# A change to a kernel

A Trainium2 kernel in raw Bass. Each change is traced through the code before it is run; then its result is given, and at the end why.

## The kernel

This version passes the check below. Parts that the changes do not touch are left out, as marked.

~~~python
import numpy as np
import concourse.bass as bass
from concourse import mybir
from contextlib import ExitStack
G, J, DIN = 4096, 50, 3
HEADS = 4
F0, F1, F2 = 64, 128, 64
P = 128
GH = 2
STEPS = G // (P * GH)
J_EDGES = 2 * (J - 1) + J
CJ = 4
NCH = (J + CJ - 1) // CJ
NCOL = CJ * P
# ... lines 15 to 34 stand in the diff
def joints(c):
# ... lines 36 to 41 stand in the diff
    ctx = ExitStack()
    with ctx:
        def sb(name, shape, dt=fp32):
            return ctx.enter_context(nc.sbuf_tensor(name, shape, dt))
        def sem(name):
            return ctx.enter_context(nc.semaphore(name))
# ... lines 48 to 51 left out
        X2 = sb("X2", [P, GH, J * P])
        X2f = X2[:].rearrange("p a n -> p (a n)")
        setup_at = [0]
        def setup_const(name, dtype=fp32):
            p, n = A[name].shape
            consts[name] = X2f[0:p, setup_at[0]:setup_at[0] + n].bitcast(dtype)
            setup_at[0] += n
            return consts[name]
        W0T, abd0 = setup_const("W0T"), setup_const("abd0")
        raw0 = setup_const("raw0")
        W1T, R1T, abd1, W1 = setup_const("W1T"), setup_const("R1T"), setup_const("abd1"), const("W1")
        W2T, R2T, abd2, W2 = setup_const("W2T"), setup_const("R2T"), setup_const("abd2"), const("W2")
# ... lines 64 to 70 stand in the diff
        wq1, wq2, mw1, mw2, wout = (const(n) for n in ("wq1", "wq2", "mw1", "mw2", "wout"))
        rw, w1, w2, b2 = const("rw"), const("w1"), const("w2"), const("b2")
# ... lines 73 to 77 left out
            return vec[:, VEC[name]:VEC[name] + 1]
# ... lines 79 to 94 stand in the diff
        N4 = GH * JP * HEADS
        NS = GH * (JP + 2) * 8
        R = sb("R", [P, 2 * NS + 6 * N4])
        DX = R[:, 0:2 * NCOL].rearrange("p (a n) -> p a n", a=2)
        DR = R[:, 2 * NCOL:6 * NCOL].rearrange("p (g a n) -> p g a n", g=GH, a=2)
        TA = R[:, 6 * NCOL:8 * NCOL].rearrange("p (a n) -> p a n", a=2)
        S = R[:, 0:NS].rearrange("p (a j r) -> p a j r", a=GH, r=8)
# ... lines 102 to 105 left out
        Pt = sb("Pt", [P, 4 * CJ, 2, 3, JS * HEADS], bf16)
# ... lines 107 to 113 stand in the diff
        S2 = X1[:, 4 * NCOL:4 * NCOL + NS].rearrange("p (a j r) -> p a j r", a=GH, r=8)
        S0 = X1[:, 4 * NCOL + NS:t0].rearrange("p (a j r) -> p a j r", a=GH, r=8)
# ... lines 116 to 122 left out
        TB = sb("TB", [P, NCOL])
        def edge_scores(l):
# ... lines 125 to 133 stand in the diff
        HOT_D = SQ[0:EH, 0, 2 * J:2 * J + 2 * JP].rearrange("e (t j) -> e t j", t=2)
        CN = R[:, 2 * NCOL:2 * NCOL + J * JP // 2].bitcast(bf16).rearrange("p (j i) -> p j i", j=J)
# ... lines 136 to 141 left out
        HG = SQ[:, 0, 0:2 * P].rearrange("p (g n) -> p g n", g=GH)
# ... lines 143 to 149 stand in the diff
        RG = DX[:, 1, 0:CJ * RR // 2].bitcast(bf16).rearrange("p (q k n) -> p q k n", q=CJ, k=3)
        RP = sb("RP", [RR, NCOL], bf16)
# ... lines 152 to 169 left out
        tix = sb("tix", [P, 4, 8], u32)
# ... lines 171 to 180 stand in the diff
        seeded = sem("seeded")
# ... lines 182 to 184 left out
        sr_sb = sem("sr_sb")
        s_ps = sem("s_ps")
# ... lines 187 to 193 left out
        y_pad = sem("y_pad")
# ... lines 195 to 200 left out
        t_ok = sem("t_ok")
        z_ps = sem("z_ps")
        zs_ok = sem("zs_ok")
        sq_ok = sem("sq_ok")
        v_ps = sem("v_ps")
        vw_sb = sem("vw_sb")
# ... lines 207 to 210 left out
        r_ps = sem("r_ps")
        u_ok = sem("u_ok")
        x_ok = sem("x_ok")
# ... lines 214 to 248 left out
        en_ok = sem("en_ok")
        hot_ok = sem("hot_ok")
        cn_ps = sem("cn_ps")
        flag_ok = sem("flag_ok")
# ... lines 253 to 263 left out
        def _(sp):
# ... lines 265 to 270 left out
            def step(s, chain):
                sp.wait_ge(y_ok, s + 2)
                for gh in range(GH):
                    sp.dma_start(X0[:, gh, :, :], A["x"][s + 1, gh]).then_inc(x0_in, 16)
# ... lines 275 to 277 left out
            sp.wait_ge(flag_ok, 1)
# ... lines 279 to 286 left out
        def _(pool):
# ... lines 288 to 291 left out
            nc.gpsimd.memset(A2[:], 0.0)
# ... lines 293 to 307 stand in the diff
                        pool.wait_ge(d_ps, s * AGG + 1)
                    o = c * NCOL
                    nc.gpsimd.tensor_tensor(DX[:, c % 2, 0:n], X1[:, o + P:o + P + n], X1[:, o:o + n],
# ... lines 311 to 317 stand in the diff
                with pool.Fori(0, STEPS) as s:
# ... lines 319 to 323 left out
        def _(pe):
# ... lines 325 to 332 left out
            mm(bank[1][:, 0:F1], W1T[:], C1[:], start=True, stop=False)
# ... lines 334 to 340 stand in the diff
            pe.wait_ge(hot_ok, 1)
# ... lines 342 to 346 left out
            pe.wait_ge(setup_sb, 2)
            def keep_warm(k, b=bV):
                for _ in range(k):
                    mm(b[:], sel1[:, 0, :], sel1[:, 0:4, :].rearrange("p j f -> p (j f)"), start=True, stop=True)
# ... lines 351 to 398 left out
            def step(s, chain):
                pe.wait_ge(y_ok, s + 2)
                pe.wait_ge(hid_sb, s * E * MT + 1)
# ... lines 402 to 421 stand in the diff
                        keep_warm(32)
                        pe.wait_ge(parts_ok, s * 2 + l)
                        for k in range(4):
                            atp = bA[k // 2][k % 2][:].bitcast(bf16)
                            for t in range(2):
                                for q in range(CJ):
                                    src = Pt[:, k * CJ + q, t, :, :].rearrange("p k n -> p (k n)")
# ... lines 429 to 433 left out
                    def product_d(n):
# ... lines 435 to 437 left out
                        if k > 0:
                            pe.wait_ge(d_sb, s * AGG + k)
# ... lines 440 to 447 left out
                    def spread_alpha(n):
                        c, gh = task(l, n)
                        k, cols = a0 + n, joints(c) * P
                        if k >= 2:
                            pe.wait_ge(t_ok, s * AGG + k)
                        o = (c // JS) * NCOL
                        for sign in range(2):
# ... lines 455 to 457 left out
                            else:
                                for g in range(GH):
                                    last = mm(b[64 * g:64 * g + 64, 0:cols], sel2[:, c % JS, :],
# ... lines 461 to 478 stand in the diff
                            for g in range(GH):
                                mm(z[64 * g:64 * g + 64, 0:cols], WR2[:], X2[:, g, o:o + cols], start=True, stop=False,
                                   skip_group_check=True)
# ... lines 482 to 527 stand in the diff
                        own(n)
# ... lines 529 to 534 left out
                    for n in range(NT[l] + 2):
# ... lines 536 to 541 left out
                        if 1 <= n <= NT[l]:
                            if n - 1 >= early:
# ... lines 544 to 555 stand in the diff
                    for q in range(CJ):
                        last = nc.tensor.transpose(bank[0][:].bitcast(bf16)[0:RR, q * P:q * P + P],
                                                   RG[:, q, :, :].rearrange("p k n -> p (k n)"), identb[:])
# ... lines 559 to 574 stand in the diff
                    last = nc.tensor.transpose(bank[1][:, t * P:t * P + P], Xn[:, t, :], ident[:])
# ... lines 576 to 647 left out
            pe.wait_ge(flag_ok, 1)
# ... lines 649 to 655 left out
        @block.scalar
# ... lines 657 to 667 stand in the diff
                    with act.Fori(0, J) as jp:
                        if l == 1 and again:
                            A_(XJ[:, 0, :], X1[:, bass.ds(jp * P, P)], ACT.Copy).then_inc(g_xj, 1)
                        if l == 2 and again:
                            A_(XJ, X2[:, :, bass.ds(jp * P, P)], ACT.Copy).then_inc(g_xj, 1)
                        act.wait_ge(ge_in, ((s * 3 + l) * 2 + again) * J + jp + 1)
                        A_(GW, GW, ACT.Exp).then_inc(ge_out, 1)
                        if l and again:
# ... lines 676 to 678 left out
                            if l == 1:
                                A_(HG[:, 0, :], bank[6][:, 0:P], ACT.Copy)
                                A_(HG[:, 1, :], bank[7][:, 0:P], ACT.Copy).then_inc(g_at, 1)
                            else:
                                A_(HG[:, 0, :], bank[6][:, 0:P], ACT.Copy).then_inc(g_at, 1)
            def numerators(s, l, F):
                act.wait_ge(f_ok, s * 3 + l + 1)
# ... lines 686 to 709 stand in the diff
                    if l and chain:
                        numerators(s, l, Fb)
                        for k in range(2):
                            act.wait_ge(at_ps, s * 8 + 4 * (l - 1) + k + 1)
                            A_(AT[:, 0, k, :], bA[0][k][0:AR, :].bitcast(bf16), ACT.Copy).then_inc(at_act, 1)
                    if l == 0:
                        for b in range(4):
                            act.wait_ge(yt_ps, s * 4 + b + 1)
                            n = min(4, NCH - 4 * b) * P
                            A_(YT[:, 4 * b * P:4 * b * P + n], bank[4 + b][:, 0:n], ACT.Copy).then_inc(yt_sb, 1)
                    def take_d(n):
                        c, gh = task(l, n)
                        k, cols = a0 + n, joints(c) * P
                        act.wait_ge(d_ps, s * AGG + k + 2)
                        if l == 1:
                            if n >= 2:
                                act.wait_ge(t_ok, s * AGG + k)
                            A_(DR[:, gh, c % 2, 0:cols], bD[:, 0:cols], ACT.Copy).then_inc(d_sb, 1)
                        else:
                            if n >= 3:
                                act.wait_ge(t_ok, s * AGG + k - 1)
                            A_(HS[c % 3][:, 0:cols], bD[:, 0:cols], ACT.Copy).then_inc(d_sb, 1)
                    def square(n):
# ... lines 733 to 751 stand in the diff
                        take_d(0)
                    for n in range(NT[l] + 1):
                        if l == 1 and n < NT[l] and chain:
# ... lines 755 to 769 stand in the diff
                A_(Q1, bank[2][:], ACT.Silu).then_inc(q1_sb, 1)
                act.wait_ge(q2_ps, s + 1)
                A_(QC[:, :, 3:], bank[3][:].rearrange("p (b t) -> p b t", b=GH), ACT.Copy).then_inc(q2_sb, 1)
                act.wait_ge(cv_ok, s + 1)
                A_(QD, QD, ACT.Silu, bias=v("cb")).then_inc(cs_self, 1)
                act.wait_ge(cs_self, s + 1)
                A_(QS, QD, ACT.Square).then_inc(cs_ok, 1)
                for m in range(2):
                    act.wait_ge(mh_ps, s * 2 + m + 1)
                    A_(MH[:, m, :], bank[6 - m][:], ACT.Silu).then_inc(mh_sb, 1)
                act.wait_ge(rt_ps, s + 1)
                A_(RT[:], bank[7][:], ACT.Copy).then_inc(rt_sb, 1)
# ... lines 782 to 784 left out
                A_(XT[:], bank[1][:], ACT.Copy).then_inc(xt_sb, 1)
# ... lines 786 to 788 left out
                for k in range(E * MT):
# ... lines 790 to 796 left out
                    A_(HD[:, e % 2, m, :], bank[4 + k % 4][:], ACT.Gelu,
                       bias=vec[:, FB1 + k:FB1 + k + 1]).then_inc(hid_sb, 1)
# ... lines 799 to 804 left out
            act.wait_ge(flag_ok, 1)
# ... lines 806 to 816 left out
        def _(dve):
            TT, TS, STT = nc.vector.tensor_tensor, nc.vector.tensor_scalar, nc.vector.scalar_tensor_tensor
# ... lines 819 to 823 left out
            nc.vector.tensor_copy(A0b[:].rearrange("p d r -> p (d r)"), bank[0][:, 0:24])
# ... lines 825 to 832 stand in the diff
            nc.vector.tensor_copy(EN, edges).then_inc(en_ok, 1)
# ... lines 834 to 849 left out
            nc.vector.tensor_copy(flag[:], other[:]).then_inc(flag_ok, 1)
            dve.wait_ge(setup_sb, 2)
            def step(s, chain, warm_up=False):
                per_step, first = (LINKS, LINKS_FIRST) if chain else (LINKS_ANY, LINKS_FIRST_ANY)
                links[0] = 0 if warm_up else first
                def link(ins):
                    links[0] += 1
# ... lines 857 to 869 stand in the diff
                        last = fn(lambda k: Pt[:, 0:rows16, t, k, 0:(m1 - m0) * 4],
# ... lines 871 to 965 left out
                def attend_any(s, l):
# ... lines 967 to 982 left out
                    def scores(jp):
                        for gh in range(GH):
                            TT(per_gh(GW, gh), every_joint(Sl[:, gh, jp + 1, 0:4]), order(Sl[:, gh, 1:JP + 1, 4:8]), ALU.add)
                        TS(GK, CN[:, jp, :], 0.0, NEG, ALU.is_equal, ALU.mult)
                        dve.drain()
                        STT(GW, GW, 0.2, GW, ALU.mult, ALU.max)
                        dve.drain()
                        for gh in range(GH):
                            TT(per_gh(GW, gh), per_gh(GW, gh), order(GK.unsqueeze(2).to_broadcast([P, JP, 4])), ALU.add)
                        dve.drain()
# ... lines 993 to 1035 left out
                    def group(jp1, g, fn):
                        gi = s * GROUPS + (0 if l == 1 else GROUPS1) + jp1 * ng + g
                        dve.wait_ge(g_mm, gi + 1)
                        for n in range(4 * g, min(4 * g + 4, nt)):
                            c, gh = task(l, n)
                            cols, o = joints(c) * P, c * NCOL
                            dst = X2[:, gh, o:o + cols] if l == 1 else X1[:, o:o + cols]
# ... lines 1043 to 1053 left out
                    with dve.Fori(0, J) as jp:
# ... lines 1055 to 1063 left out
                        sets(lambda part, al, re: TT(part(2), re, part(1), ALU.subtract), 8, GW, GR).then_inc(g_parts, 1)
# ... lines 1065 to 1080 left out
                if warm_up:
                    for part in range(7):
                        attend_0(s, part)
# ... lines 1084 to 1091 stand in the diff
                            attend_chain(l)
                        else:
                            attend_any(s, l)
                    def neighbours(n):
                        c, gh = task(l, n)
                        k, cols = a0 + n, joints(c) * P
# ... lines 1098 to 1104 stand in the diff
                            return
                        if l == 2:
                            dve.wait_ge(t_ok, s * AGG + k + 1)
                            dve.wait_ge(d_sb, s * AGG + a0 + min(n + 2, NCH))
# ... lines 1109 to 1114 left out
                        else:
# ... lines 1116 to 1122 stand in the diff
                        TT(ta[:, 0:cols], ap[:, 0:cols], DR[:, slot, c % 2, 0:cols], ALU.mult)
                        if c == 0:
                            nc.vector.memset(TB[:, 0:P], 0.0)
                        else:
# ... lines 1127 to 1144 stand in the diff
                    link(TT(vp, rp, RG[:, :, 0, :], ALU.subtract))
# ... lines 1146 to 1153 stand in the diff
                        last = nc.vector.bn_stats(st[:, t, :], src)
# ... lines 1155 to 1163 left out
                def row(k):
# ... lines 1165 to 1262 left out
def _layout(i):
# ... lines 1264 to 1284 left out
    rows0 = np.zeros((16, HEADS, F0 // HEADS), f)
    for h in range(HEADS):
# ... lines 1287 to 1297 stand in the diff
    chain = ((abs(apart) <= 1) & (np.arange(JP) < J)[None]).astype(f)
# ... lines 1299 to 1302 left out
        return np.eye(k, dtype=f) - f(1.0 / k)
    def twin(x):
# ... lines 1305 to 1322 stand in the diff
        for j in range(JS):
# ... lines 1324 to 1326 left out
    cols = [t["bg1"], twice(t["bg2"]), twice(t["g0"]), twice(t["b0"]), t["g1"], t["b1"], twice(t["g2"]), twice(t["b2"]),
            m["conv_q_b"]] + [m["conv_q_w"][:, 0, k] for k in range(4)]
# ... lines 1329 to 1353 left out
~~~

## The check

Each version is built for the chip and then run in the instruction-level simulator with its race detector on. The run must end, and the outputs must be finite and agree with the reference within bounds. A version can fail by a data race, a semaphore race, a deadlock, NaN or inf, wrong values, a read of memory that it has not written, or a refusal by the build. The simulator fills memory that was never written with NaN and refuses most reads of bytes that still belong to an earlier tile.

## Change 1, to the kernel above

~~~diff
--- before.py
+++ after.py
@@ -15,20 +15,26 @@
 JP = NCH * CJ
 JS = 10
 AR = 3 * JS * HEADS
-NT = [NCH, GH * NCH, NCH]
-T0 = [0, NCH, 3 * NCH]
-TASKS = 4 * NCH
-AGG = TASKS - NCH
+NG = (NCH + 3) // 4
+NT0 = 4 * (NG - 1) + J - CJ * CJ * (NG - 1)
+NT = [NT0, GH * NCH, NCH]
+T0 = [0, NT0, NT0 + GH * NCH]
+TASKS = NT0 + 3 * NCH
+AGG = 3 * NCH
+PAIRS = [(n + 1) // 2 for n in NT]
+P0 = [0, PAIRS[0], PAIRS[0] + PAIRS[1]]
+NPAIR = sum(PAIRS)
+BATCHES = [(n + 3) // 4 for n in NT]
+B0 = [0, BATCHES[0], BATCHES[0] + BATCHES[1]]
+NBATCH = sum(BATCHES)
+SQN = 6
 TOK = GH * 2 * P
 E, FF = 8, 512
 MT = FF // P
 HID = 256
 GROUPS1, GROUPS2 = (J + 1) * 7, (J + 1) * 4
 GROUPS = GROUPS1 + GROUPS2
-VR = GH * NCH
-SR = 8 * NCH
-C1S = (NCH + 1) // 2
-SR1 = C1S * GH * 8
+VR = 32
 RR = 3 * VR
 NEG = -3.0e38
 EPS = 1e-5
@@ -36,6 +42,8 @@
     return min(CJ, J - CJ * c)
 def task(l, n):
     return (n // GH, n % GH) if l == 1 else (n, None)
+def task0(n):
+    return n // 4, n % 4, CJ if n < 4 * (NG - 1) else 1
 def build(nc, A, out):
     fp32, bf16, i32, u32 = mybir.dt.float32, mybir.dt.bfloat16, mybir.dt.int32, mybir.dt.uint32
     ALU, ACT = mybir.AluOpType, mybir.ActivationFunctionType
@@ -64,7 +72,7 @@
         C1, C2, ones, ident = (const(n) for n in ("C1", "C2", "ones", "ident"))
         V1, V2 = const("V1"), const("V2")
         sel1f, sel2f = setup_const("sel1"), setup_const("sel2")
-        selr1f, selr2f = setup_const("selr1"), setup_const("selr2")
+        ohf = setup_const("oh")
         vec = const("vec")
         rows = const("rows")
         fpW = const("fpW")
@@ -79,16 +87,15 @@
         edges, iota = setup_const("edges", i32), setup_const("iota")
         chain_counts = setup_const("chain")
         A0b = sb("A0b", [P, DIN, 8])
-        A1 = sb("A1", [P, 2 * SR1 - 16])
-        A2 = sb("A2", [P, 2 * SR - 8])
+        A1 = sb("A1", [P, 16 + 16 + 16])
+        A2 = sb("A2", [P, 24 + 8 + 24])
         WR1 = sb("WR1", [P, F1])
         WR2 = sb("WR2", [P, F2])
-        W0bd = sb("W0bd", [P, CJ, P])
+        W0bd = sb("W0bd", [P, P])
         bgc = sb("bgc", [P, 2])
         sel1 = sb("sel1b", [AR, JS, P], bf16)
         sel2 = sb("sel2b", [AR, JS, F2], bf16)
-        selr1 = sb("selr1b", [RR, GH * NCH, P], bf16)
-        selr2 = sb("selr2b", [RR, NCH, P], bf16)
+        oh = sb("ohb", [RR, VR], bf16)
         identb = sb("identb", [P, P], bf16)
         X0 = sb("X0", [P, GH, J, DIN])
         dX0 = sb("dX0", [P, GH, J + 1, DIN])
@@ -107,7 +114,7 @@
         AT = sb("AT", [AR, 2, GH, 2 * CJ * P], bf16)
         NY = GH * NCH * CJ * 16
         y0 = 2 * MT * TOK + 3 * N4
-        Y = X2f[:, y0:y0 + NY].rearrange("p (c a j r) -> p c a j r", c=NCH, a=GH, r=16)
+        Y = X2f[:, y0:y0 + NY].rearrange("p (x a r) -> p x a r", a=GH, r=16)
         YT = X2f[:, y0 + NY:y0 + NY + NCH * P]
         X1 = sb("X1", [P, (J + 1) * P])
         t0 = 4 * NCOL + 2 * NS
@@ -125,9 +132,9 @@
             at = X2f[:, 2 * MT * TOK:2 * MT * TOK + 3 * N4] if l < 2 else X1[:, 0:3 * N4]
             return at.rearrange("p (k a n) -> p k a n", k=3, a=GH)
         def score_rows(l):
-            at = X2f[0:SR1, 0:2 * NCOL] if l < 2 else X1[0:SR, 4 * NCOL:6 * NCOL]
+            at = X2f[:, 0:2 * NCOL] if l < 2 else X1[:, 4 * NCOL:6 * NCOL]
             return at.rearrange("p (g n) -> p g n", g=2)
-        SQ = sb("SQ", [P, 2, NCOL])
+        SQ = sb("SQ", [P, SQN, NCOL])
         EH = J_EDGES // 2
         EN = SQ[0:EH, 1, 0:4]
         HOT_S = SQ[0:EH, 0, 0:2 * J].rearrange("e (t j) -> e t j", t=2)
@@ -143,7 +150,7 @@
         GY = X1[:, 0:GH * J * 12].rearrange("p (g j r) -> p g j r", g=GH, r=12)
         GT4 = X1[:, GH * J * 12:GH * J * 12 + J * 12].rearrange("p (j h d) -> p j h d", h=HEADS, d=DIN)
         NVR = CJ * VR
-        VW = TA[0:VR, 1, :]
+        VW = TA[:, 1, :]
         VB = TA[:, 0, 0:NVR]
         RV = TB[:, 0:NVR]
         RN = DX[:, 0, 0:NVR]
@@ -171,10 +178,42 @@
         gw = sb("gw", [P, 4, 2])
         gate, tif = LG, PB
         HD = X2f[:, 0:2 * MT * TOK].rearrange("p (a m t) -> p a m t", a=2, m=MT)
-        bank = [ctx.enter_context(nc.psum_tensor(f"bank{i}", [P, NCOL], fp32)) for i in range(8)]
+        banks = ctx.enter_context(nc.psum_tensor("bank", [P, 8, NCOL], fp32))
+        bank = [banks[:, i, :] for i in range(8)]
         bD, bV = bank[0], bank[5]
         bA = [[bank[1], bank[2]], [bank[6], bank[7]]]
         bZ = [bank[3], bank[4]]
+        bZ0 = [bank[3], bank[4], bank[6], bank[7]]
+        bR = [banks[:, 1:3, :], banks[:, 6:8, :]]
+        def score_view(l, b, gh, h):
+            if l == 1:
+                t = bank[6 + b].rearrange("p (c j i g r) -> p i c j g r", c=CJ, j=CJ, i=2, g=GH)
+            else:
+                t = bank[6 + b].rearrange("p (j c g i r) -> p c i j g r", j=CJ, c=2, g=GH, i=4)
+            return t[:, h, :, :, gh, :]
+        def joint_view(l, b, gh, h):
+            x = S[:, gh, 1 + 32 * b:33 + 32 * b if b == 0 else 49, :]
+            if l == 1:
+                return x[:, 16 * h:16 * h + 16, :].rearrange("p (c j) r -> p c j r", j=CJ)
+            return x.rearrange("p (i c j) r -> p c i j r", c=2, j=CJ)[:, h, :, :, :]
+        X1c = X1[:, 0:(NG - 1) * CJ * NCOL].rearrange("p (c x) -> p c x", x=NCOL)
+        def out0(n):
+            g, j, nc_ = task0(n)
+            if nc_ == 1:
+                return X1[:, (CJ * (NCH - 1) + j) * P:(CJ * (NCH - 1) + j + 1) * P].unsqueeze(1)
+            return X1c[:, CJ * g:CJ * g + CJ, j * P:j * P + P]
+        def pair_out(l, m):
+            if l == 0:
+                g, j, nc_ = task0(2 * m)
+                if nc_ == 1:
+                    o = (CJ * (NCH - 1) + j) * P
+                    return X1[:, o:o + 2 * P]
+                return X1c[:, CJ * g:CJ * g + CJ, j * P:j * P + 2 * P]
+            if l == 1:
+                o = m * NCOL
+                return X2[:, :, o:o + joints(m) * P]
+            o, e = 2 * m * NCOL, min(2 * (m + 1) * NCOL, J * P)
+            return X1[:, o:e]
         c_loaded = sem("c_loaded")
         setup_ps = sem("setup_ps")
         setup_sb = sem("setup_sb")
@@ -293,15 +332,14 @@
             nc.gpsimd.memset(X1[:, J * P:], 0.0)
             nc.gpsimd.memset(QC[:], 0.0).then_inc(seeded, 1)
             pool.wait_ge(seeded, 1)
-            pool.wait_ge(setup_sb, 2)
-            nc.gpsimd.memset(Y[:].rearrange("p c a j r -> p (c a j r)"), 1.0).then_inc(y_pad, 1)
+            pool.wait_ge(flag_ok, 1)
+            nc.gpsimd.memset(Y[:].rearrange("p x a r -> p (x a r)"), 1.0).then_inc(y_pad, 1)
             def step(s, chain):
                 if chain:
                     pool.wait_ge(parts_ok, s * 2 + 1)
                 for c in range(NCH) if chain else ():
                     n = joints(c) * P
-                    last = min(NCH - 1, (CJ * c + joints(c)) // CJ)
-                    pool.wait_ge(x_ok, s * TASKS + last + 1)
+                    pool.wait_ge(x_ok, s * NPAIR + PAIRS[0])
                     if c >= 2:
                         pool.wait_ge(d_ps, s * AGG + GH * (c - 1) + 1)
                     else:
@@ -311,7 +349,7 @@
                                             ALU.subtract).then_inc(dx_ok, 1)
                 pool.wait_ge(fp_ps, s + 1)
                 nc.gpsimd.tensor_tensor(carrier[:, 0:1], mhalf[:], mhalf[:], ALU.add)
-                nc.gpsimd.memset(Y[:].rearrange("p c a j r -> p (c a j r)"), 1.0).then_inc(y_pad, 1)
+                nc.gpsimd.memset(Y[:].rearrange("p x a r -> p (x a r)"), 1.0).then_inc(y_pad, 1)
             pool.wait_ge(flag_ok, 1)
             graph = pool.value_load(flag[0:1, 0:1])
             with pool.If(graph == 0):
@@ -334,7 +372,7 @@
             mm(bank[1][:, 0:F1], R1T[:], C1[:], start=False, stop=True)
             mm(bank[2][:, 0:F2], W2T[:], C2[0:F2, 0:F2], start=True, stop=False)
             mm(bank[2][:, 0:F2], R2T[:], C2[0:F2, 0:F2], start=False, stop=True)
-            for q in range(CJ * GH):
+            for q in range(GH):
                 last = mm(bank[3][:, F0 * q:F0 * q + F0], raw0[:, P * q:P * q + P], C2[0:F0, 0:F0], start=True, stop=True)
             last.then_inc(setup_ps, 1)
             pe.wait_ge(setup_sb, 2)
@@ -402,20 +440,18 @@
                 for b in range(4):
                     for c in range(4 * b, min(4 * b + 4, NCH)):
                         last = nc.tensor.transpose(bank[4 + b][:, (c - 4 * b) * P:(c - 4 * b + 1) * P],
-                                                   Y[:, c, :, :, :].rearrange("p a j r -> p (a j r)"), ident)
+                                                   Y[:, CJ * c:CJ * c + CJ, :, :].rearrange("p x a r -> p (x a r)"), ident)
                     last.then_inc(yt_ps, 1)
                 for l in range(3):
-                    base, a0 = T0[l], T0[l] - NCH
+                    base, a0 = T0[l], T0[l] - NT0
                     if l == 0:
                         pe.wait_ge(yt_sb, s * 4 + 4)
                     else:
                         pe.wait_ge(sr_sb, s * 2 + l)
                         SC = score_rows(l)
-                        nr = SR1 if l == 1 else SR
                         for b in range(2):
                             for q in range(CJ):
-                                last = nc.tensor.transpose(bank[6 + b][:, q * nr:q * nr + nr], SC[:, b, q * P:q * P + P],
-                                                           ident[0:nr, 0:nr])
+                                last = nc.tensor.transpose(bank[6 + b][:, q * P:q * P + P], SC[:, b, q * P:q * P + P], ident)
                         last.then_inc(s_ps, 1)
                     def alpha_parts():
                         pe.wait_ge(exp_ok, s * 3 + l + 1)
@@ -461,18 +497,22 @@
                                               AT[:, sign, g, o:o + cols], start=True, stop=True)
                         last.then_inc(a_ps, 1)
                     def own(n):
+                        k = base + n
+                        if l == 0:
+                            g, j, nc_ = task0(n)
+                            if n >= 4:
+                                pe.wait_ge(sq_ok, s * TASKS + k - 3)
+                            mm(bZ0[n % 4][:, 0:nc_ * P], W0bd[32 * j:32 * j + 32, :],
+                               YT[32 * j:32 * j + 32, CJ * g * P:(CJ * g + nc_) * P],
+                               start=True, stop=True).then_inc(z_ps, 1)
+                            return
                         c, gh = task(l, n)
-                        k, cols = base + n, joints(c) * P
+                        cols = joints(c) * P
                         o = c * NCOL
                         z = bZ[k % 2]
-                        if k >= 2:
-                            pe.wait_ge(zs_ok, s * TASKS + k - 1)
-                            pe.wait_ge(sq_ok, s * TASKS + k - 1)
-                        if l == 0:
-                            for j in range(joints(c)):
-                                last = mm(z[:, j * P:j * P + P], W0bd[:, j, :], YT[:, c * P:c * P + P], start=True, stop=True)
-                            last.then_inc(z_ps, 1)
-                        elif l == 1:
+                        pe.wait_ge(zs_ok, s * TASKS + k - 1)
+                        pe.wait_ge(sq_ok, s * TASKS + k - 1)
+                        if l == 1:
                             mm(z[:, 0:cols], WR1[64 * gh:64 * gh + 64, :], X1[64 * gh:64 * gh + 64, o:o + cols],
                                start=True, stop=False)
                         else:
@@ -482,46 +522,61 @@
                     def plus_neighbours(n):
                         c, gh = task(l, n)
                         k, cols = base + n, joints(c) * P
-                        pe.wait_ge(t_ok, s * AGG + k - NCH + 2)
-                        mm(bZ[k % 2][:, 0:cols], (C1 if l == 1 else C2)[:], TA[:, (k - NCH) % 2, 0:cols],
+                        pe.wait_ge(t_ok, s * AGG + k - NT0 + 2)
+                        mm(bZ[k % 2][:, 0:cols], (C1 if l == 1 else C2)[:], TA[:, (k - NT0) % 2, 0:cols],
                            start=False, stop=True, skip_group_check=(l == 2)).then_inc(z_ps, 1)
-                    def variance(n):
-                        c, gh = task(l, n)
-                        k, cols = base + n, joints(c) * P
-                        pe.wait_ge(sq_ok, s * TASKS + k + 1)
-                        row = c if gh is None else gh * NCH + c
-                        mm(bV[0:VR, 0:cols], (V1 if l == 1 else V2)[:, VR - 1 - row:2 * VR - 1 - row], SQ[:, k % 2, 0:cols],
-                           start=(n == 0), stop=(n == NT[l] - 1), skip_group_check=True).then_inc(v_ps, 1)
-                    def spread_rstd(n):
-                        c, gh = task(l, n)
-                        k, cols = base + n, joints(c) * P
-                        if n >= 4:
-                            pe.wait_ge(u_ok, s * TASKS + k - 3)
-                        sel = selr2[:, c, :] if gh is None else selr1[:, gh * NCH + c, :]
-                        mm(bA[n % 2][n // 2 % 2][:, 0:cols], sel, RP[:, 0:cols], start=True, stop=True)\
-                            .then_inc(r_ps, 1)
-                    def scores(n):
-                        c, gh = task(l, n)
-                        cols, o = joints(c) * P, c * NCOL
-                        pe.wait_ge(x_ok, s * TASKS + base + n + 1)
-                        if l == 0:
-                            w = SR1 - 16 * (c % C1S + 1)
-                            last = mm(bank[3 + c // C1S][0:SR1, 0:cols], A1[:, w:w + SR1], X1[:, o:o + cols],
-                                      start=(c % C1S == 0), stop=(c in (C1S - 1, NCH - 1)), skip_group_check=True)
-                        else:
-                            w = SR - 8 * (c + 1)
-                            last = mm(bank[3 + gh][0:SR, 0:cols], A2[:, w:w + SR], X2[:, gh, o:o + cols],
-                                      start=(c == 0), stop=(c == NCH - 1), skip_group_check=True)
-                        if n == NT[l] - 1:
+                    def width(n):
+                        return task0(n)[2] * P if l == 0 else joints(task(l, n)[0]) * P
+                    def variance(i):
+                        tasks = range(4 * i, min(4 * i + 4, NT[l]))
+                        pe.wait_ge(sq_ok, s * TASKS + base + tasks[-1] + 1)
+                        for n in tasks:
+                            q, cols = n % 4, width(n)
+                            v = V1[:, VR - 1 - i:2 * VR - 1 - i] if l == 1 else V2[:, VR - 2 - 2 * i:2 * VR - 2 - 2 * i]
+                            last = mm(bV[32 * q:32 * q + 32, 0:cols], v, SQ[:, n % SQN, 0:cols],
+                                      start=(i == 0), stop=(n + 4 >= NT[l]), skip_group_check=True)
+                        last.then_inc(v_ps, 1)
+                    def spread_rstd(m):
+                        if m >= 2:
+                            pe.wait_ge(u_ok, s * NPAIR + P0[l] + m - 1)
+                        for n in range(2 * m, min(2 * m + 2, NT[l])):
+                            q, i, cols = n % 4, n // 4, width(n)
+                            b = bR[m % 2][:, n % 2, 0:cols]
+                            if l == 1:
+                                r = VR // 4 * q + i
+                                last = mm(b, oh[:, r:r + 1].to_broadcast([RR, P]), RP[:, 0:cols], start=True, stop=True)
+                            else:
+                                r = VR // 4 * q + 2 * i
+                                for g in range(GH):
+                                    last = mm(b[64 * g:64 * g + 64, :], oh[:, r + g:r + g + 1].to_broadcast([RR, 64]),
+                                              RP[:, 0:cols], start=True, stop=True)
+                        last.then_inc(r_ps, 1)
+                    def scores(i):
+                        pe.wait_ge(x_ok, s * NPAIR + P0[l] + min(2 * i + 2, PAIRS[l]))
+                        slots = 2 if l == 0 else 4
+                        k = i % slots
+                        for n in range(4 * i, min(4 * i + 4, NT[l])):
+                            q, cols = n % 4, width(n)
+                            b = bank[3 + i // slots][32 * q:32 * q + 32, 0:cols]
+                            if l == 0:
+                                b = b.rearrange("p (c t) -> p c t", t=P)
+                                last = mm(b, A1[:, 16 - 16 * k:48 - 16 * k], out0(n), start=(k == 0), stop=(k == slots - 1),
+                                          skip_group_check=True)
+                            else:
+                                c, gh = task(l, n)
+                                o = c * NCOL
+                                last = mm(b, A2[:, 24 - 8 * k:56 - 8 * k], X2[:, gh, o:o + cols], start=(k == 0),
+                                          stop=(k == slots - 1), skip_group_check=True)
+                        if 4 * i + 4 >= NT[l]:
                             last.then_inc(sr_ps, 1)
-                    def projection(n):
-                        pe.wait_ge(x_ok, s * TASKS + base + n + 1)
-                        for j in range(CJ * n, CJ * n + joints(n)):
+                    def projection(m):
+                        pe.wait_ge(x_ok, s * NPAIR + P0[l] + m + 1)
+                        for j in range(2 * CJ * m, min(2 * CJ * (m + 1), J)):
                             for gh in range(GH):
                                 r = slice(64 * gh, 64 * gh + 64)
                                 last = mm(bank[3 + gh][:, 0:P], X1[r, j * P:j * P + P], fpW[r, j * P:j * P + P],
                                           start=(j == 0), stop=(j == J - 1))
-                        if n == NCH - 1:
+                        if m == PAIRS[l] - 1:
                             last.then_inc(fp_ps, 1)
                     early = 2 if l and chain else 0
                     for n in range(early):
@@ -544,12 +599,12 @@
                                 own(n - 1)
                             if l:
                                 plus_neighbours(n - 1)
-                        if n >= 2:
-                            variance(n - 2)
+                        if n >= 2 and ((n - 2) % 4 == 3 or n - 2 == NT[l] - 1):
+                            variance((n - 2) // 4)
                     pe.wait_ge(vw_sb, s * 3 + l + 1)
                     keep_warm(1)
                     for q in range(CJ):
-                        last = nc.tensor.transpose(bank[0][:, q * VR:q * VR + VR], VW[:, q * P:q * P + P], ident[0:VR, 0:VR])
+                        last = nc.tensor.transpose(bank[0][:, q * P:q * P + P], VW[:, q * P:q * P + P], ident)
                     last.then_inc(vt_ps, 1)
                     keep_warm(18)
                     pe.wait_ge(rg_ok, s * 3 + l + 1)
@@ -559,16 +614,15 @@
                     last.then_inc(rg_ps, 1)
                     keep_warm(4)
                     pe.wait_ge(rp_ok, s * 3 + l + 1)
-                    for n in range(NT[l] + 3):
-                        if n < NT[l]:
-                            spread_rstd(n)
-                        if n >= 3:
-                            if n == 3:
-                                keep_warm(5)
-                            if l < 2:
-                                scores(n - 3)
-                            else:
-                                projection(n - 3)
+                    for m in range(PAIRS[l] + 2):
+                        if m < PAIRS[l]:
+                            spread_rstd(m)
+                        if m == 2:
+                            keep_warm(5)
+                        if m >= 2 and l == 2:
+                            projection(m - 2)
+                        if m >= 2 and l < 2 and (m % 2 == 1 or m == PAIRS[l] + 1):
+                            scores((m - 2) // 2)
                 keep_warm(26)
                 pe.wait_ge(h_ok, s + 1)
                 for t in range(4):
@@ -657,11 +711,10 @@
         def _(act):
             A_ = nc.scalar.activation
             act.wait_ge(setup_ps, 1)
-            A_(W0bd[:].rearrange("p j f -> p (j f)"), bank[3][:], ACT.Copy)
+            A_(W0bd[:], bank[3][:, 0:P], ACT.Copy)
             A_(sel1[:].rearrange("p j f -> p (j f)"), sel1f[:], ACT.Copy)
             A_(sel2[:].rearrange("p j f -> p (j f)"), sel2f[:], ACT.Copy)
-            A_(selr1[:].rearrange("p j f -> p (j f)"), selr1f[:], ACT.Copy)
-            A_(selr2[:].rearrange("p j f -> p (j f)"), selr2f[:], ACT.Copy)
+            A_(oh[:], ohf[:], ACT.Copy)
             A_(identb[:], ident[:], ACT.Copy).then_inc(setup_sb, 1)
             def softmax_any(s, l):
                 for again in range(2):
@@ -686,24 +739,16 @@
                 A_(F[:].rearrange("p k n -> p (k n)"), F[:].rearrange("p k n -> p (k n)"), ACT.Exp).then_inc(exp_ok, 1)
             def step(s, chain):
                 for l in range(3):
-                    base, a0 = T0[l], T0[l] - NCH
+                    base, a0 = T0[l], T0[l] - NT0
                     if l:
                         act.wait_ge(sr_ps, s * 2 + l)
                         SC = score_rows(l)
-                        nr = SR1 if l == 1 else SR
-                        A_(SC[:, 0, :], bank[3][0:nr, :], ACT.Copy)
-                        A_(SC[:, 1, :], bank[4][0:nr, :], ACT.Copy).then_inc(sr_sb, 1)
+                        A_(SC[:, 0, :], bank[3][:], ACT.Copy)
+                        A_(SC[:, 1, :], bank[4][:], ACT.Copy).then_inc(sr_sb, 1)
                         act.wait_ge(s_ps, s * 2 + l)
                         for gh in range(GH):
-                            if l == 2:
-                                last = A_(S[:, gh, 1:JP + 1, :].rearrange("p (c q) r -> p q c r", q=CJ),
-                                          bank[6 + gh][:, 0:CJ * SR].rearrange("p (q c r) -> p q c r", q=CJ, r=8), ACT.Copy)
-                            else:
-                                for b, chunks in ((0, C1S), (1, NCH - C1S)):
-                                    j0 = 1 + CJ * C1S * b
-                                    t = bank[6 + b][:, 0:CJ * SR1].rearrange("p (q c g r) -> p q c g r", q=CJ, c=C1S, g=GH)
-                                    last = A_(S[:, gh, j0:j0 + CJ * chunks, :].rearrange("p (c q) r -> p q c r", q=CJ),
-                                              t[:, :, 0:chunks, gh, :], ACT.Copy)
+                            for h in range(2):
+                                last = A_(joint_view(l, 0, gh, h), score_view(l, 0, gh, h), ACT.Copy)
                         last.then_inc(s_sb, 1)
                     if l and not chain:
                         softmax_any(s, l)
@@ -733,19 +778,22 @@
                         c, gh = task(l, n)
                         k, cols = base + n, joints(c) * P
                         act.wait_ge(z_ps, s * TASKS + k + 1)
-                        if k >= 2:
-                            act.wait_ge(v_ps, s * TASKS + k - 1)
-                        bias = bgc[:, l - 1:l] if l else 0.0
+                        if n >= SQN:
+                            act.wait_ge(v_ps, s * NBATCH + B0[l] + (n - SQN) // 4 + 1)
+                        bias = bgc[:, l - 1:l]
                         o = c * NCOL
                         dst = X2[:, gh, o:o + cols] if l == 1 else X1[:, o:o + cols]
                         A_(dst, bZ[k % 2][:, 0:cols], ACT.Identity, bias=bias).then_inc(zs_ok, 1)
-                        A_(SQ[:, k % 2, 0:cols], bZ[k % 2][:, 0:cols], ACT.Square, bias=bias).then_inc(sq_ok, 1)
-                    def gelu(n):
-                        c, gh = task(l, n)
-                        k, cols = base + n, joints(c) * P
-                        o = c * NCOL
-                        act.wait_ge(u_ok, s * TASKS + k + 1)
-                        dst = X2[:, gh, o:o + cols] if l == 1 else X1[:, o:o + cols]
+                        A_(SQ[:, n % SQN, 0:cols], bZ[k % 2][:, 0:cols], ACT.Square, bias=bias).then_inc(sq_ok, 1)
+                    def square_0(n):
+                        cols = task0(n)[2] * P
+                        act.wait_ge(zs_ok, s * TASKS + n + 1)
+                        if n >= SQN:
+                            act.wait_ge(v_ps, s * NBATCH + (n - SQN) // 4 + 1)
+                        A_(SQ[:, n % SQN, 0:cols], bZ0[n % 4][:, 0:cols], ACT.Square).then_inc(sq_ok, 1)
+                    def gelu(m):
+                        act.wait_ge(u_ok, s * NPAIR + P0[l] + m + 1)
+                        dst = pair_out(l, m)
                         A_(dst, dst, ACT.Gelu, bias=v(f"b{l}"), scale=v(f"g{l}"))\
                             .then_inc(x_ok, 1)
                     if l == 2 and chain:
@@ -755,15 +803,17 @@
                             take_d(n)
                         if l == 2 and n + 1 < NT[l] and chain:
                             take_d(n + 1)
-                        if 1 <= n <= NT[l]:
+                        if 1 <= n <= NT[l] and l:
                             square(n - 1)
-                    act.wait_ge(v_ps, s * TASKS + base + NT[l])
-                    A_(VW, bV[0:VR, :], ACT.Copy).then_inc(vw_sb, 1)
+                        if 1 <= n <= NT[l] and l == 0:
+                            square_0(n - 1)
+                    act.wait_ge(v_ps, s * NBATCH + B0[l] + BATCHES[l])
+                    A_(VW, bV[:], ACT.Copy).then_inc(vw_sb, 1)
                     A_(carrier[:, 2:3], mhalf[:], ACT.Gelu)
                     act.wait_ge(rg_ps, s * 3 + l + 1)
                     A_(RP[:], bank[0][0:RR, 0:NCOL // 2].bitcast(bf16), ACT.Copy).then_inc(rp_ok, 1)
-                    for n in range(NT[l]):
-                        gelu(n)
+                    for m in range(PAIRS[l]):
+                        gelu(m)
                 act.wait_ge(xt_ps, s * 2 + 1)
                 A_(XT[:], bank[1][:], ACT.Copy).then_inc(xt_sb, 1)
                 act.wait_ge(q1_ps, s + 1)
@@ -825,8 +875,8 @@
             dve.wait_ge(seeded, 1)
             for gh in range(GH):
                 r = slice(64 * gh, 64 * gh + 64)
-                nc.vector.tensor_copy(A1[r, SR1 - 16 + 8 * gh:SR1 - 8 + 8 * gh], bank[0][r, 32:40])
-            nc.vector.tensor_copy(A2[:, SR - 8:SR], bank[0][:, 40:48])
+                nc.vector.tensor_copy(A1[r, 16 + 8 * gh:24 + 8 * gh], bank[0][r, 32:40])
+            nc.vector.tensor_copy(A2[:, 24:32], bank[0][:, 40:48])
             nc.vector.tensor_copy(bgc[:], bank[0][:, 48:50])
             nc.vector.tensor_copy(WR1[:], bank[1][:, 0:F1])
             nc.vector.tensor_copy(WR2[:], bank[2][:, 0:F2]).then_inc(setup_sb, 1)
@@ -857,13 +907,8 @@
                     ins.then_inc(dve_link, 1)
                     dve.wait_ge(dve_link, s * per_step + links[0])
                 def write_y(gh, heads12):
-                    for c0, c1 in ((0, NCH - 1), (NCH - 1, NCH)):
-                        a, b = CJ * c0, min(CJ * c1, J)
-                        w4 = (b - a) // (c1 - c0)
-                        for r0, src in ((0, heads12[:, a:b, :]), (12, X0[:, gh, a:b, :])):
-                            n = src.shape[2]
-                            last = nc.vector.tensor_copy(Y[:, c0:c1, gh, 0:w4, r0:r0 + n],
-                                                         src.rearrange("p (c j) r -> p c j r", j=w4))
+                    nc.vector.tensor_copy(Y[:, 0:J, gh, 0:12], heads12)
+                    last = nc.vector.tensor_copy(Y[:, 0:J, gh, 12:15], X0[:, gh, :, :])
                     return last
                 def sets(fn, rows16, *tensors):
                     for t, (m0, m1) in enumerate(((0, JS), (JS, NCH))):
@@ -1084,8 +1129,15 @@
                     assert links[0] == first, links[0]
                     return
                 for l in range(3):
-                    base, a0 = T0[l], T0[l] - NCH
+                    base, a0 = T0[l], T0[l] - NT0
                     if l:
+                        dve.wait_ge(s_ps, s * 2 + l)
+                        for gh in range(GH):
+                            for h in range(1 if l == 1 else 2):
+                                t = score_view(l, 1, gh, h)
+                                nc.vector.tensor_copy(joint_view(l, 1, gh, h), t[:, 0:4 if l == 1 else 2, :, :])
+                            t = score_view(l, 1, gh, 1 if l == 1 else 0)
+                            nc.vector.tensor_copy(S[:, gh, 49:J + 1, :], t[:, 0 if l == 1 else 2, 0:J - 48, :])
                         dve.wait_ge(s_sb, s * 2 + l)
                         pad_scores(S)
                         if chain:
@@ -1098,7 +1150,7 @@
                         slot = gh or 0
                         if not chain:
                             if k >= 2:
-                                dve.wait_ge(z_ps, s * TASKS + NCH + k - 1)
+                                dve.wait_ge(z_ps, s * TASKS + NT0 + k - 1)
                             o = c * NCOL
                             dst = X2[:, gh, o:o + cols] if l == 1 else X1[:, o:o + cols]
                             nc.vector.tensor_copy(TA[:, k % 2, 0:cols], dst).then_inc(t_ok, 1)
@@ -1116,7 +1168,7 @@
                             dve.wait_ge(d_sb, s * AGG + k + 1)
                         dve.wait_ge(a_ps, s * AGG + k + 1)
                         if k >= 2:
-                            dve.wait_ge(z_ps, s * TASKS + NCH + k - 1)
+                            dve.wait_ge(z_ps, s * TASKS + NT0 + k - 1)
                         dve.wait_ge(t_ok, s * AGG + k + 1)
                         ap, am = bA[k % 2]
                         ta = TA[:, k % 2, :]
@@ -1127,18 +1179,35 @@
                             TT(TB[:, 0:P], am[:, 0:P], DR[:, slot, (c - 1) % 2, NCOL - P:NCOL], ALU.mult)
                         link(TT(TB[:, P:cols], am[:, P:cols], DR[:, slot, c % 2, 0:cols - P], ALU.mult))
                         TT(ta[:, 0:cols], ta[:, 0:cols], TB[:, 0:cols], ALU.subtract).then_inc(t_ok, 1)
-                    def normalise(n):
-                        c, gh = task(l, n)
-                        k, cols = base + n, joints(c) * P
-                        o = c * NCOL
-                        dve.wait_ge(r_ps, s * TASKS + k + 1)
-                        dst = X2[:, gh, o:o + cols] if l == 1 else X1[:, o:o + cols]
-                        TT(dst, dst, bA[n % 2][n // 2 % 2][:, 0:cols], ALU.mult).then_inc(u_ok, 1)
+                    def take_z0(n):
+                        cols = task0(n)[2] * P
+                        dve.wait_ge(z_ps, s * TASKS + n + 1)
+                        nc.vector.tensor_copy(out0(n), bZ0[n % 4][:, 0:cols].rearrange("p (c t) -> p c t", t=P))\
+                            .then_inc(zs_ok, 1)
+                    def normalise(m):
+                        dve.wait_ge(r_ps, s * NPAIR + P0[l] + m + 1)
+                        dst, b = pair_out(l, m), bR[m % 2]
+                        if l == 0 and task0(2 * m)[2] > 1:
+                            dst = dst.rearrange("p c (j t) -> p c j t", t=P)
+                            b = b.rearrange("p j (c t) -> p c j t", t=P)
+                        elif l == 0:
+                            dst, b = dst.rearrange("p (j t) -> p j t", t=P), b[:, :, 0:P]
+                        elif l == 1:
+                            b = b[:, :, 0:joints(m) * P]
+                        elif 2 * m + 1 < NCH:
+                            dst = dst.rearrange("p (j t) -> p j t", t=NCOL)
+                        else:
+                            b = b[:, 0, 0:joints(2 * m) * P]
+                        TT(dst, dst, b, ALU.mult).then_inc(u_ok, 1)
                     if l:
                         for n in range(NT[l]):
                             neighbours(n)
+                    else:
+                        for n in range(NT[l]):
+                            take_z0(n)
                     dve.wait_ge(vt_ps, s * 3 + l + 1)
-                    link(TS(VB, bank[0][:, 0:NVR], EPS, None, ALU.add))
+                    link(TS(VB.rearrange("p (q a n) -> p q a n", q=CJ, a=4),
+                            bank[0].rearrange("p (q a n) -> p q a n", q=CJ, a=4)[:, :, :, 0:VR // 4], EPS, None, ALU.add))
                     rsqrt(RV, VB, RN)
                     vp, rp = (x.rearrange("p (q n) -> p q n", q=CJ) for x in (VB, RV))
                     link(nc.vector.tensor_copy(RG[:, :, 0, :], rp))
@@ -1146,8 +1215,8 @@
                     link(nc.vector.tensor_copy(RG[:, :, 1, :], vp))
                     TT(RG[:, :, 2, :], vp, RG[:, :, 1, :], ALU.subtract).then_inc(rg_ok, 1)
                     dve.wait_ge(zs_ok, s * TASKS + base + NT[l])
-                    for n in range(NT[l]):
-                        normalise(n)
+                    for m in range(PAIRS[l]):
+                        normalise(m)
                 def stats(srcs):
                     n = len(srcs)
                     for t, src in enumerate(srcs):
@@ -1287,11 +1356,11 @@
         rows0[3 * h:3 * h + 3, h] = t["W0"].reshape(DIN, HEADS, -1)[:, h]
     rows0[12:15] = t["R0"].reshape(DIN, HEADS, -1)
     rows0[15] = t["bg0"].reshape(HEADS, -1)
-    raw = np.zeros((F0, CJ, GH, GH, CJ, 16), f)
+    raw = np.zeros((F0, GH, CJ, GH, 16), f)
     for j in range(CJ):
         for g in range(GH):
-            raw[:, j, g, g, j, :] = rows0.reshape(16, F0).T
-    o["raw0"] = raw.reshape(F0, CJ * GH * P)
+            raw[:, g, j, g, :] = rows0.reshape(16, F0).T
+    o["raw0"] = raw.reshape(F0, GH * P)
     o["edges"] = t["edge_index"].reshape(2, 2, J_EDGES // 2).transpose(2, 0, 1).reshape(J_EDGES // 2, 4)
     o["iota"] = np.broadcast_to(np.arange(JP, dtype=f)[None], (P, JP))
     apart = np.arange(J)[:, None] - np.arange(JP)[None]
@@ -1305,18 +1374,12 @@
         z = np.zeros_like(x)
         return np.block([[x, z], [z, x]])
     o["C1"], o["C2"] = centre(F1), twin(centre(F2))
-    v1, v2 = np.zeros((P, 2 * VR - 1), f), np.zeros((P, 2 * VR - 1), f)
+    v1, v2 = np.zeros((P, 2 * VR - 1), f), np.zeros((P, 2 * VR - 2), f)
     v1[:, VR - 1] = 1.0 / F1
-    v2[:F2, VR - 1] = 1.0 / F2
-    v2[F2:, VR - 1 + NCH] = 1.0 / F2
+    v2[:F2, VR - 2] = 1.0 / F2
+    v2[F2:, VR - 1] = 1.0 / F2
     o["V1"], o["V2"] = v1, v2
-    r1, r2 = np.zeros((RR, GH * NCH, P), f), np.zeros((RR, NCH, P), f)
-    for part in range(3):
-        for c in range(NCH):
-            for g in range(GH):
-                r1[VR * part + g * NCH + c, g * NCH + c] = 1.0
-                r2[VR * part + g * NCH + c, c, F2 * g:F2 * g + F2] = 1.0
-    o["selr1"], o["selr2"] = r1.reshape(RR, -1), r2.reshape(RR, -1)
+    o["oh"] = np.concatenate([np.eye(VR, dtype=f)] * 3)
     o["ones"], o["ident"] = np.ones((P, P), f), np.eye(P, dtype=f)
     for name, width in (("sel1", F1), ("sel2", F2)):
         s = np.zeros((3, JS, HEADS, JS, HEADS, width // HEADS), f)
~~~

### Trace

1. Hunks in order.
   - Constants: NCH=13, JP=52, NG=4, NT0=12+50-48=14, NT=[14,26,13], T0=[0,14,40], TASKS=53, AGG=39, PAIRS=[7,13,7], P0=[0,7,20], NPAIR=27, BATCHES=[4,7,4], B0=[0,4,11], NBATCH=15, VR=32, RR=96.
   - `selr1`, `selr2` become `oh`; A1, A2, W0bd shrink; SQ grows to 6 slots; Y is relabelled; VW takes 128 partitions; `banks` is one PSUM tensor; view helpers are added.
   - Pool: Y memset waits on `flag_ok`; x_ok count changes.
   - PE: own, variance, spread_rstd, scores, projection, transposes. ACT: score copies, square_0, paired gelu. DVE: score copies, write_y, take_z0, paired normalise, VB view. Host layout: raw0, V2, oh.

2. Space. SQ adds 4*2048 = 8192 B. Removed are 6656+3328 B of selectors, 1536 B of W0bd, 640 B of A1 and 576 B of A2. The total shrinks. PSUM is 8*2 KiB, exactly its 16 KiB.

3. Is the early Y memset safe? `flag_ok` implies ACT's setup copies of sel1f, sel2f and ohf from X2f, through PE's wait on `setup_sb`. Y starts at y0 = 4096+3*416 = 5344. The printed constants up to ohf are raw0 256, sel1 1280, sel2 640, oh 32 and several operands about 128 wide, roughly 3000 floats. Y lies above them. Exact widths of W0T and the abd operands are not printed, but about 2300 spare floats remain. DVE reads of later constants precede its `flag_ok`.

4. Layer 0 own. Y transposed puts joint x, half a, row r at partition 32x+16a+r. `raw[:, g, j, g, :]` gives W0bd rows (j,g,r), columns 64g+f. Task 0 multiplies partitions 0:32 over columns 0:512; task 7 uses 96:128 over 512:1024; task 13 uses 32:64 over 1536:1664 and gives joint 49. The Trainium skill's TensorE page admits tile starts 0/32/64/96. Bank n%4 always pairs with row tile j, so no two row tiles share a bank.

5. Layer 0 bank reuse. DVE `take_z0` reads, increments zs_ok; `square_0` waits `zs_ok >= n+1`, so ACT and DVE never read one bank together. Task 4 waits sq_ok >= 1, task 13 waits 10. Banks 4, 6 and 7 first held YT transposes, closed by `yt_sb, s * 4 + 4`; bank 3 had its first use here before too.

6. zs_ok now has two incrementing engines. Can a wait be met by the wrong one? ACT's first layer 1 increment follows square_0(13), which waited for 14, so all DVE increments come first. Next step's DVE increments follow z_ps of work after this step's projection. Counts 14, 40, 53 agree. At k=14, own waits 13 and task 12 was the last user of bank 3 among z tasks.

7. SQ ring. Task 6 reuses slot 0 and waits v_ps batch count 1; task 10 reuses slot 4 and waits 2; layer 1 task 25 overwrites task 19 (batch 4) and waits (19//4)+1=5 batches. PE issues batch 0 at n=5, needing squares 0..3 only, and batch 1 at n=9, needing squares up to 7 that need batch 0. No cycle. Across layers ACT waited all batches before VW. Final calls: layer 0 n=15 gives batch 3 (tasks 12,13), layer 2 n=14 gives batch 3.

8. Variance placement. V1 slice [31-i,63-i) puts the sum in row i; V2 slice [30-2i,62-2i) uses rows 2i and 2i+1, within width 62. Rows stay under 8. Each quadrant's i=0 matmul covers 512 columns, so all of bV is written before ACT reads 128 rows. Clearing is per quadrant, so four `start` flags in one bank do not disturb each other. V1 width is 63; i=0 ends at 63.

9. Transposed VW column is 128q+32a+n; VB takes n<8, giving 32q+8a+n. RG and RP then have rows 32k+r, r=8a+n, matching `oh` as three identities and r = 8q+i or 8q+2i+g. Unused rows are zero plus EPS, so rsqrt stays finite. RG needs 192 floats of DX's 512.

10. Spread and normalise. Pair 0 uses banks 1,2, pair 1 banks 6,7, pair 2 waits u_ok 1. Layer 0 pair 5 is group 2, joints 2 and 3, shape [P,4,2,128] both sides; pair 6 is [P,2,128]. Layer 1 pair 12 is [P,2,256]. Layer 2 pair 6 has 2m+1=13, so [P,256], and pair_out ends at 6400. Only one TT input is PSUM.

11. Scores, layer 0. Calls come at m=3,5,7,8 for i=0..3; x_ok waits are 2,4,6,7. Layer 1 calls at odd 3..13 and at 14 give i=0..6, waits up to 13. `sr_ps` fires once each. Bank 4 has groups whose `stop` is never set: layer 0 tasks 10,11 and all of layer 1's i=4..6. Could reading them be refused? The skill's PSUM page says last_mm has no effect and a synchronised mid-group read is allowed; the old variance already left columns 256:512 without a stop and they were read, under `skip_group_check=True`. Every quadrant and column is written at k=0.

12. Score views. Layer 1: column (c,j,i,g,r) has size 4*4*2*2*8=512; joint = 32b+16h+4c+j. DVE's b=1 fills S 33:49 and 49:51 from c=0, h=1, which is task 12,13 at k=1. Layer 2: q=2*(c%2)+gh, k=(c//2)%4; joint = 32b+8i+4h+j; chunk 12 is i=2,h=0 in bank 7. Both agree.

13. ACT reads bank 6 and DVE bank 7, with disjoint S bytes. S overlays DX, whose PE readers precede s_ps. DVE then reads its own S writes with no semaphore printed on them. `pad_scores(S)` is left out, but its pads must be ordered before attend_chain reads; a later waited DVE instruction covers earlier ones in the strict FIFO, the pattern of the TB memset before `link(TT(TB...))`. This remains the thinnest point, as the ending of pad_scores is unseen. PE's next use of bank 7 follows parts_ok or DVE's group data.

14. take_z0 writes X1, formerly ACT's work. PE's projection reads precede z_ps in order, and pool's DX reads precede d_ps. Normalise waits `zs_ok` for DVE's own writes.

15. Neighbour indexing: TA uses k-NT0 in PE and a0+n in DVE; z_ps waits use NT0+k-1; equal. Pool waits x_ok 7, all of layer 0. Projection covers joints 8m to 50 with fp_ps at m=6. Omitted lines that might wait on x_ok, u_ok, r_ps or v_ps with old counts cannot be checked.

16. No printed line yields a fault. The riskiest new access is DVE's writing of S from bank 7; `dve.wait_ge(s_ps, s * 2 + l)` orders the bank read and the ordered padding covers the following read. A pass is forecast, with residual risk of a race there.

Verdict before the run: it passes the check (chance of passing: 77 in 100).

### Result

The version passed the check.

## Why change 1 passed

A near version failed with a data race:

~~~text
RaceCondition: Single-core race (core 0)
READ(X2) without proper synchronization with prior op WRITE(X2) which is Pool instruction #12, but this READ is only synchronized with Pool instructions through #11.
Prior Instruction I-186 :  PL Memset wait:S[setup_sb]>=2 out=[dt.float32@X2_set+5344:[[12800, 128], [1, 1664]]] mode=Const constant=1065353216  update:S[y_pad]++1
Current Instruction I-5673 : DVE TensorTensor wait:S[en_ok]>=2 out=[dt.float32@X2_set+2803:[[12800, 128], [1, 2600]]] in=[dt.float32@X2_set+2803:[[12800, 128], [1, 2600]], dt.bfloat16@R_set+2048:[[8448, 128], [1, 2600]]] op=AluOpType.not_equal  update:S[en_ok]++1
~~~

From that version to this one:

~~~diff
--- before.py
+++ after.py
@@ -333,5 +333,5 @@
             nc.gpsimd.memset(QC[:], 0.0).then_inc(seeded, 1)
             pool.wait_ge(seeded, 1)
-            pool.wait_ge(setup_sb, 2)
+            pool.wait_ge(flag_ok, 1)
             nc.gpsimd.memset(Y[:].rearrange("p x a r -> p (x a r)"), 1.0).then_inc(y_pad, 1)
             def step(s, chain):
@@ -444,5 +444,5 @@
                     last.then_inc(yt_ps, 1)
                 for l in range(3):
-                    base, a0 = T0[l], T0[l] - NCH
+                    base, a0 = T0[l], T0[l] - NT0
                     if l == 0:
                         pe.wait_ge(yt_sb, s * 4 + 4)
@@ -740,5 +740,5 @@
             def step(s, chain):
                 for l in range(3):
-                    base, a0 = T0[l], T0[l] - NCH
+                    base, a0 = T0[l], T0[l] - NT0
                     if l:
                         act.wait_ge(sr_ps, s * 2 + l)
@@ -1130,5 +1130,5 @@
                     return
                 for l in range(3):
-                    base, a0 = T0[l], T0[l] - NCH
+                    base, a0 = T0[l], T0[l] - NT0
                     if l:
                         dve.wait_ge(s_ps, s * 2 + l)
~~~

The tight place is Pool's early memset of `Y`. `y0 = 2 * MT * TOK + 3 * N4` is 4096 + 1248 = 5344, and the message gives 1664 floats there, so it covers X2 5344 to 7008. DVE's `not_equal` runs in place on 2600 floats from 2803, up to 5403. The two share 59 floats. J*JP is 2600, so these are very likely the `chain_counts`.

The kernel before had the constants elsewhere. `raw0` was 768 floats longer, and `selr1` and `selr2` took 4992 where `oh` takes 32. That is 5728 more, so the same array would begin at 8531, above `Y`, if nothing else moved. There `pool.wait_ge(setup_sb, 2)` was enough. With the smaller constants the array slides under `Y`.

In the near version the memset (I-186) waits only for `setup_sb`, and nothing orders it with I-5673; the message names exactly this pair. The passing version has `pool.wait_ge(flag_ok, 1)`. DVE increments `flag_ok` at `nc.vector.tensor_copy(flag[:], other[:]).then_inc(flag_ok, 1)`. The comparison itself is in left-out lines, likely before that copy, and the pass agrees. The other three lines that differ change `a0` from `T0[l] - NCH` to `T0[l] - NT0` (13 to 14, so the near version's `a0` was one too high); they do not touch the setup instructions that the message names. The rule, from the message, is that an access to bytes another engine wrote must be synchronized with that write.

On a chip. No chip run of this version is shown, and a pass in the simulator leaves that open.

The trace in hindsight. The forecast was right. Step 3 decided it, with "DVE reads of later constants precede its `flag_ok`", though that rested on left-out lines. It added up only as far as `ohf` and did not notice that the later 2600 floats reach 5403 and cross `Y`. Its "about 2300 spare floats remain" is low: `edges` (4) and `iota` (52) lie before 2803, so `ohf` ends at 2747 or lower and at least 2597 remain. Step 16 says "The riskiest new access is DVE's writing of S"; the near run shows the `Y` memset was the access that could break. Step 13 guessed at the end of `pad_scores`, and step 15 left omitted waits open. The pass settles both for the paths that ran in the simulator, as well as step 11's doubt about groups without a `stop`.

To carry over. When a change shrinks constants packed into a buffer that is later reused, recompute the end of every constant, the last ones included, against each early write there, and check that the write waits for that constant's last reader.
